# Start-up rearranged: the transposed ids are evacuated by two engines, their DRAM round trip moves to the Activation queue, and the W_top1 split and first moves are reordered

A Trainium2 kernel in raw Bass, reviewed for correctness before it was run.

## The reference

~~~python
import numpy as np
import jax
import jax.numpy as jnp
def _softmax(x, axis=-1):
    return jax.nn.softmax(x, axis=axis)
def _gelu(x):
    return jax.nn.gelu(x, approximate=True)
def _silu(x):
    return jax.nn.silu(x)
def _sigmoid(x):
    return jax.nn.sigmoid(x)
def _layernorm(x, axis=-1, eps=1e-05):
    m = jnp.mean(x, axis=axis, keepdims=True)
    v = jnp.var(x, axis=axis, keepdims=True)
    return (x - m) / jnp.sqrt(v + eps)
def _scatter_add(tgt, idx, src, axis=0):
    return tgt.at[idx].add(src)
def _segment_sum(src, seg, n):
    return jax.ops.segment_sum(src, seg, n)
kernel_name = 'mk_dlrm_tower_d1_rec_r8_87a5d5'
def setup_inputs(seed: int=0):
    np.random.seed(seed)
    _w = jnp.asarray
    def _rec_inputs():
        import jax
        import jax.numpy as jnp
        _tk = jax.random.key(seed)
        dense_ctx = jax.random.normal(jax.random.fold_in(_tk, 190), (2048, 16), jnp.float32)
        ids = jnp.stack([jax.random.randint(jax.random.fold_in(_tk, 200 + f), (2048,), 0, v, jnp.int32) for f, v in enumerate([1250, 1250, 1250, 12500, 125000, 1250, 125000, 1000, 1000, 1000, 125000, 1000, 1000, 1250, 1250, 1000, 1250, 1000, 1000, 12500, 1000, 1250, 1000, 1250, 1000, 1000, 12500, 1000, 1000, 1250, 1250, 1250])], axis=1)
        tbl_0 = 0.05 * jax.random.normal(jax.random.fold_in(_tk, 500 + 0), (1250, 64), jnp.float32)
        tbl_1 = 0.05 * jax.random.normal(jax.random.fold_in(_tk, 500 + 1), (1250, 64), jnp.float32)
        tbl_2 = 0.05 * jax.random.normal(jax.random.fold_in(_tk, 500 + 2), (1250, 64), jnp.float32)
        tbl_3 = 0.05 * jax.random.normal(jax.random.fold_in(_tk, 500 + 3), (12500, 64), jnp.float32)
        tbl_4 = 0.05 * jax.random.normal(jax.random.fold_in(_tk, 500 + 4), (125000, 64), jnp.float32)
        tbl_5 = 0.05 * jax.random.normal(jax.random.fold_in(_tk, 500 + 5), (1250, 64), jnp.float32)
        tbl_6 = 0.05 * jax.random.normal(jax.random.fold_in(_tk, 500 + 6), (125000, 64), jnp.float32)
        tbl_7 = 0.05 * jax.random.normal(jax.random.fold_in(_tk, 500 + 7), (1000, 64), jnp.float32)
        tbl_8 = 0.05 * jax.random.normal(jax.random.fold_in(_tk, 500 + 8), (1000, 64), jnp.float32)
        tbl_9 = 0.05 * jax.random.normal(jax.random.fold_in(_tk, 500 + 9), (1000, 64), jnp.float32)
        tbl_10 = 0.05 * jax.random.normal(jax.random.fold_in(_tk, 500 + 10), (125000, 64), jnp.float32)
        tbl_11 = 0.05 * jax.random.normal(jax.random.fold_in(_tk, 500 + 11), (1000, 64), jnp.float32)
        tbl_12 = 0.05 * jax.random.normal(jax.random.fold_in(_tk, 500 + 12), (1000, 64), jnp.float32)
        tbl_13 = 0.05 * jax.random.normal(jax.random.fold_in(_tk, 500 + 13), (1250, 64), jnp.float32)
        tbl_14 = 0.05 * jax.random.normal(jax.random.fold_in(_tk, 500 + 14), (1250, 64), jnp.float32)
        tbl_15 = 0.05 * jax.random.normal(jax.random.fold_in(_tk, 500 + 15), (1000, 64), jnp.float32)
        tbl_16 = 0.05 * jax.random.normal(jax.random.fold_in(_tk, 500 + 16), (1250, 64), jnp.float32)
        tbl_17 = 0.05 * jax.random.normal(jax.random.fold_in(_tk, 500 + 17), (1000, 64), jnp.float32)
        tbl_18 = 0.05 * jax.random.normal(jax.random.fold_in(_tk, 500 + 18), (1000, 64), jnp.float32)
        tbl_19 = 0.05 * jax.random.normal(jax.random.fold_in(_tk, 500 + 19), (12500, 64), jnp.float32)
        tbl_20 = 0.05 * jax.random.normal(jax.random.fold_in(_tk, 500 + 20), (1000, 64), jnp.float32)
        tbl_21 = 0.05 * jax.random.normal(jax.random.fold_in(_tk, 500 + 21), (1250, 64), jnp.float32)
        tbl_22 = 0.05 * jax.random.normal(jax.random.fold_in(_tk, 500 + 22), (1000, 64), jnp.float32)
        tbl_23 = 0.05 * jax.random.normal(jax.random.fold_in(_tk, 500 + 23), (1250, 64), jnp.float32)
        tbl_24 = 0.05 * jax.random.normal(jax.random.fold_in(_tk, 500 + 24), (1000, 64), jnp.float32)
        tbl_25 = 0.05 * jax.random.normal(jax.random.fold_in(_tk, 500 + 25), (1000, 64), jnp.float32)
        tbl_26 = 0.05 * jax.random.normal(jax.random.fold_in(_tk, 500 + 26), (12500, 64), jnp.float32)
        tbl_27 = 0.05 * jax.random.normal(jax.random.fold_in(_tk, 500 + 27), (1000, 64), jnp.float32)
        tbl_28 = 0.05 * jax.random.normal(jax.random.fold_in(_tk, 500 + 28), (1000, 64), jnp.float32)
        tbl_29 = 0.05 * jax.random.normal(jax.random.fold_in(_tk, 500 + 29), (1250, 64), jnp.float32)
        tbl_30 = 0.05 * jax.random.normal(jax.random.fold_in(_tk, 500 + 30), (1250, 64), jnp.float32)
        tbl_31 = 0.05 * jax.random.normal(jax.random.fold_in(_tk, 500 + 31), (1250, 64), jnp.float32)
        _rk = jax.random.fold_in(_tk, 7)
        W_top1 = 0.0441942 * jax.random.normal(jax.random.fold_in(_tk, 801), (512, 512), jnp.float32)
        W_top2 = 0.0441942 * jax.random.normal(jax.random.fold_in(_tk, 802), (512, 256), jnp.float32)
        W_top3 = 0.0625 * jax.random.normal(jax.random.fold_in(_tk, 803), (256, 1), jnp.float32)
        b_top1 = jnp.zeros((512,), jnp.float32)
        b_top2 = jnp.zeros((256,), jnp.float32)
        return (dense_ctx, ids, tbl_0, tbl_1, tbl_2, tbl_3, tbl_4, tbl_5, tbl_6, tbl_7, tbl_8, tbl_9, tbl_10, tbl_11, tbl_12, tbl_13, tbl_14, tbl_15, tbl_16, tbl_17, tbl_18, tbl_19, tbl_20, tbl_21, tbl_22, tbl_23, tbl_24, tbl_25, tbl_26, tbl_27, tbl_28, tbl_29, tbl_30, tbl_31, W_top1, b_top1, W_top2, b_top2, W_top3)
    dense_ctx, ids, tbl_0, tbl_1, tbl_2, tbl_3, tbl_4, tbl_5, tbl_6, tbl_7, tbl_8, tbl_9, tbl_10, tbl_11, tbl_12, tbl_13, tbl_14, tbl_15, tbl_16, tbl_17, tbl_18, tbl_19, tbl_20, tbl_21, tbl_22, tbl_23, tbl_24, tbl_25, tbl_26, tbl_27, tbl_28, tbl_29, tbl_30, tbl_31, W_top1, b_top1, W_top2, b_top2, W_top3 = _rec_inputs()
    def _L0_rec_setup():
        import jax, jax.numpy as jnp
        import numpy as np
        NUM_FIELDS = 32
        key = jax.random.key(seed)
        x = jax.random.normal(key, (2048, NUM_FIELDS, 64), dtype=jnp.float32)
        return {'x': x}
    _L0_rec_all = _L0_rec_setup()
    _L0_rec_in = {k: v for k, v in _L0_rec_all.items() if k in ()}
    del _L0_rec_all
    return {'dense_ctx': dense_ctx, 'ids': ids, 'tbl_0': tbl_0, 'tbl_1': tbl_1, 'tbl_2': tbl_2, 'tbl_3': tbl_3, 'tbl_4': tbl_4, 'tbl_5': tbl_5, 'tbl_6': tbl_6, 'tbl_7': tbl_7, 'tbl_8': tbl_8, 'tbl_9': tbl_9, 'tbl_10': tbl_10, 'tbl_11': tbl_11, 'tbl_12': tbl_12, 'tbl_13': tbl_13, 'tbl_14': tbl_14, 'tbl_15': tbl_15, 'tbl_16': tbl_16, 'tbl_17': tbl_17, 'tbl_18': tbl_18, 'tbl_19': tbl_19, 'tbl_20': tbl_20, 'tbl_21': tbl_21, 'tbl_22': tbl_22, 'tbl_23': tbl_23, 'tbl_24': tbl_24, 'tbl_25': tbl_25, 'tbl_26': tbl_26, 'tbl_27': tbl_27, 'tbl_28': tbl_28, 'tbl_29': tbl_29, 'tbl_30': tbl_30, 'tbl_31': tbl_31, 'W_top1': W_top1, 'b_top1': b_top1, 'W_top2': W_top2, 'b_top2': b_top2, 'W_top3': W_top3}
def reference(dense_ctx, ids, tbl_0, tbl_1, tbl_2, tbl_3, tbl_4, tbl_5, tbl_6, tbl_7, tbl_8, tbl_9, tbl_10, tbl_11, tbl_12, tbl_13, tbl_14, tbl_15, tbl_16, tbl_17, tbl_18, tbl_19, tbl_20, tbl_21, tbl_22, tbl_23, tbl_24, tbl_25, tbl_26, tbl_27, tbl_28, tbl_29, tbl_30, tbl_31, W_top1, b_top1, W_top2, b_top2, W_top3):
    import jax
    import jax.numpy as jnp
    def _L0_rec_ref(x):
        import jax, jax.numpy as jnp
        import numpy as np
        NUM_FIELDS = 32
        n = x.shape[1]
        gram = jnp.einsum('bnd,bmd->bnm', x, x)
        rows, cols = jnp.triu_indices(n, k=1)
        inner_product = gram[:, rows, cols][..., None]
        return inner_product
    e = jnp.stack([tbl_0[ids[:, 0]], tbl_1[ids[:, 1]], tbl_2[ids[:, 2]], tbl_3[ids[:, 3]], tbl_4[ids[:, 4]], tbl_5[ids[:, 5]], tbl_6[ids[:, 6]], tbl_7[ids[:, 7]], tbl_8[ids[:, 8]], tbl_9[ids[:, 9]], tbl_10[ids[:, 10]], tbl_11[ids[:, 11]], tbl_12[ids[:, 12]], tbl_13[ids[:, 13]], tbl_14[ids[:, 14]], tbl_15[ids[:, 15]], tbl_16[ids[:, 16]], tbl_17[ids[:, 17]], tbl_18[ids[:, 18]], tbl_19[ids[:, 19]], tbl_20[ids[:, 20]], tbl_21[ids[:, 21]], tbl_22[ids[:, 22]], tbl_23[ids[:, 23]], tbl_24[ids[:, 24]], tbl_25[ids[:, 25]], tbl_26[ids[:, 26]], tbl_27[ids[:, 27]], tbl_28[ids[:, 28]], tbl_29[ids[:, 29]], tbl_30[ids[:, 30]], tbl_31[ids[:, 31]]], axis=1)
    z = _L0_rec_ref(e)
    z = z.reshape(z.shape[0], -1)
    h = jnp.concatenate([z, dense_ctx], axis=1)
    h = jnp.maximum(h @ W_top1 + b_top1, 0.0)
    h = jnp.maximum(h @ W_top2 + b_top2, 0.0)
    y = h @ W_top3
    return y
_drawn_inputs = setup_inputs
def setup_inputs(seed=0):
    import zlib
    import numpy as np
    out = dict(_drawn_inputs(seed))
    spreads = {'b_top1': (0.0, 0.1), 'b_top2': (0.0, 0.1)}
    factors = {}
    for name, (base, spread) in spreads.items():
        noise = np.random.default_rng([zlib.crc32(name.encode()), seed]).standard_normal(out[name].shape)
        drawn = base * np.exp(spread * noise) if base else spread * noise
        out[name] = jnp.asarray(drawn.astype(out[name].dtype))
    for name, factor in factors.items():
        out[name] = (out[name] * factor).astype(out[name].dtype)
    return out
~~~

## The kernel before

This version passed the check below.

~~~python
from contextlib import ExitStack
import concourse.bass as bass
from concourse import mybir
F32 = mybir.dt.float32
F32R = mybir.dt.float32r
F16 = mybir.dt.float16
I32 = mybir.dt.int32
ALU = mybir.AluOpType
ACT = mybir.ActivationFunctionType
BATCH, FIELDS, DIM, CTX = 2048, 32, 64, 16
P = 128
UNIT = 2 * P
UNITS = BATCH // UNIT
SELECTED = [7, 8, 9, 11, 12, 15, 17, 18, 20, 22, 24, 25]
GATHERED = [f for f in range(FIELDS) if f not in SELECTED]
N_SEL, N_GAT = len(SELECTED), len(GATHERED)
KROWS = 125
PARTS = 2
RING = 4
SEL_BANK = 2
STAGES = N_SEL // SEL_BANK
GAT_BANK = 4
Q = 4
CH = FIELDS // Q
ROUNDS = 2
PER_ROUND = 32 // ROUNDS
H1, H2 = 512, 256
J1, J2 = H1 // P, H2 // P
def grouped(fields, size):
    return [fields[i:i + size] for i in range(0, len(fields), size)]
def runs(fields):
    out, i = [], 0
    while i < len(fields):
        k = i + 1
        step = fields[k] - fields[i] if k < len(fields) else 1
        while k < len(fields) and fields[k] - fields[k - 1] == step:
            k += 1
        out.append((i, fields[i], step, k - i))
        i = k
    return out
SEL_GROUPS, GAT_GROUPS = grouped(SELECTED, SEL_BANK), grouped(GATHERED, GAT_BANK)
NS = len(SEL_GROUPS)
NG = len(GAT_GROUPS) + 1
GROUPS = NS + NG
AHEAD = RING // SEL_BANK
assert GROUPS % 2 == 0 or UNITS % 2 == 0
def pair_row(n, m):
    return n * (2 * FIELDS - 1 - n) // 2 + m - n - 1
W1_LOADS = 1 + sum(((n + 1) % CH > 0) + (-(-(n + 1) // CH) < Q) for n in range(FIELDS - 1))
def bank_of(b, g):
    return (b * GROUPS + g) % 2
def dlrm_tower_kernel(nc, dense_ctx, ids, tables, w1, b1, w2, b2, w3, out):
    chunks = [tables[f].shape[0] // KROWS for f in SELECTED]
    first_chunk = [sum(chunks[:i]) for i in range(N_SEL)]
    most = max(chunks)
    stage_chunks = [(first_chunk[SEL_BANK * g], sum(chunks[SEL_BANK * g:SEL_BANK * (g + 1)])) for g in range(STAGES)]
    with ExitStack() as ctx:
        def sb(name, shape, dt):
            return ctx.enter_context(nc.sbuf_tensor(name, shape, dt))
        def psum(name, shape, dt):
            return ctx.enter_context(nc.psum_tensor(name, shape, dt))
        def sem(name):
            return ctx.enter_context(nc.semaphore(name))
        ident = sb("ident", [P, P], F32)
        row_ids = {c: sb(f"row_ids{c}", [P, c], F32) for c in sorted(set(chunks))}
        ids_sel = sb("ids_sel", [P, BATCH // P, N_SEL], F32)
        ids_t = sb("ids_t", [N_SEL, BATCH], F16)
        ids_unit = [sb(f"ids_unit{b}", [P, 2, FIELDS], I32) for b in range(2)]
        ctx_unit = [sb(f"ctx_unit{b}", [P, 2, 32], F32) for b in range(2)]
        ids_wide = [sb(f"ids_wide{b}", [P, N_SEL, UNIT], F16) for b in range(2)]
        tabs = sb("tabs", [KROWS, sum(chunks), PARTS, DIM], F32R)
        onehot = [sb(f"onehot{r}", [KROWS, most, UNIT], F32R) for r in range(RING)]
        rows0 = sb("rows0", [P, N_GAT, 2, DIM], F32)
        rows1_prods = sb("rows1_prods", [P, N_GAT * 2 * DIM + CH * UNIT], F32)
        rows = [rows0[:], rows1_prods[:, 0:N_GAT * 2 * DIM].rearrange("p (k h d) -> p k h d", k=N_GAT, h=2)]
        prods = rows1_prods[:, N_GAT * 2 * DIM:].rearrange("p (c s) -> p c s", c=CH)
        moved = [sb(f"moved{b}", [P, SEL_BANK, P], F32) for b in range(2)]
        vecs = sb("vecs", [P, P, FIELDS], F32)
        prods_hi = sb("prods_hi", [P, CH, UNIT], F32R)
        prods_lo = sb("prods_lo", [P, CH, UNIT], F32R)
        w1_hi = sb("w1_hi", [P, CH, H1], F32R)
        w1_lo = sb("w1_lo", [P, CH, H1], F32R)
        w2_sb = sb("w2_sb", [P, J1, H2], F32)
        w3_sb = sb("w3_sb", [P, J2], F32)
        b1_sb = sb("b1_sb", [P, J1], F32)
        b2_sb = sb("b2_sb", [P, J2], F32)
        h1 = sb("h1", [P, J1, UNIT], F32)
        h2_ids = sb("h2_ids", [P, 4 * UNIT], F32)
        h2 = h2_ids[:, 0:J2 * UNIT].rearrange("p (j s) -> p j s", j=J2)
        ids_all = h2_ids[:, J2 * UNIT:].bitcast(I32).rearrange("p (t f) -> p t f", f=FIELDS)
        y = [sb(f"y{b}", [1, UNIT], F32) for b in range(2)]
        w1_stage = rows1_prods[:, 0:CH * H1].rearrange("p (c j) -> p c j", c=CH)
        stage = [h1[0:KROWS].rearrange("p j s -> p (j s)").rearrange("p (k d) -> p k d", d=DIM),
                 h2_ids[0:KROWS].rearrange("p (k d) -> p k d", d=DIM)]
        assert max(k for _, k in stage_chunks) * DIM <= J1 * UNIT
        vecs_ps = psum("vecs_ps", [P, 2, 512], F32)
        prods_ps = psum("prods_ps", [P, ROUNDS, 2, PER_ROUND, FIELDS], F32)
        h1_ps = psum("h1_ps", [P, J1, UNIT], F32)
        h2_ps = prods_ps[:, 0, 0, :, :].rearrange("p i m -> p (i m)").rearrange("p (j s) -> p j s", j=J2)
        y_ps = prods_ps[0:1, 0, 1, 0:UNIT // FIELDS, :].rearrange("p i m -> p (i m)")
        idt_ps = prods_ps[0:N_SEL].rearrange("p r h i m -> p (r h i m)")
        def sel_bank(bank):
            return vecs_ps[:, bank, :].rearrange("p (k h s) -> p k h s", k=SEL_BANK, h=2)
        def gat_bank(bank):
            return vecs_ps[:, bank, :].rearrange("p (k s) -> p k s", k=GAT_BANK)
        def of_round(t, r):
            return t.rearrange("p c (x i) -> p c x i", i=32)[:, :, :, PER_ROUND * r:PER_ROUND * (r + 1)]
        ids_scratch = nc.dram_tensor("ids_scratch", (N_SEL, BATCH), F16, kind="Internal").ap()
        ids_all_in = sem("ids_all_in")
        ids_in = [sem(f"ids_in{b}") for b in range(2)]
        ctx_in = [sem(f"ctx_in{b}") for b in range(2)]
        wide_in = [sem(f"wide_in{b}") for b in range(2)]
        stage_in = [sem(f"stage_in{b}") for b in range(2)]
        scratch_out = sem("scratch_out")
        w1_in = sem("w1_in")
        w_in = sem("w_in")
        rows_in = [sem(f"rows_in{b}") for b in range(2)]
        y_out = [sem(f"y_out{b}") for b in range(2)]
        ident_zero = sem("ident_zero")
        ident_ready = sem("ident_ready")
        row_ids_ready = sem("row_ids_ready")
        w1_zero = sem("w1_zero")
        ctx_zero = sem("ctx_zero")
        ids_float = sem("ids_float")
        ids_turned = sem("ids_turned")
        ids_t_ready = sem("ids_t_ready")
        tabs_hi_ready = sem("tabs_hi_ready")
        tabs_ready = sem("tabs_ready")
        w1_hi_ready = sem("w1_hi_ready")
        w1_ready = sem("w1_ready")
        onehot_ready = sem("onehot_ready")
        first_used = sem("first_used")
        group_full = sem("group_full")
        moved_ready = sem("moved_ready")
        sel_emptied = sem("sel_emptied")
        gat_emptied = sem("gat_emptied")
        gram_full = sem("gram_full")
        prods_step = sem("prods_step")
        hi_ready = sem("hi_ready")
        lo_ready = sem("lo_ready")
        h1_full = sem("h1_full")
        h1_ready = sem("h1_ready")
        h2_full = sem("h2_full")
        h2_ready = sem("h2_ready")
        y_full = sem("y_full")
        y_free = sem("y_free")
        y_ready = sem("y_ready")
        passed = {e: sem(f"passed_{e}") for e in ("pe", "pool", "sp")}
        block = ctx.enter_context(nc.Block())
        @block.sync
        def _(sp):
            def load_unit(n, b):
                sp.dma_start(ids_unit[b][:], ids[bass.ds(n * UNIT, UNIT), :].rearrange("(h p) f -> p h f", p=P))\
                  .then_inc(ids_in[b], 16)
                sp.dma_start(ctx_unit[b][:, :, 0:CTX],
                             dense_ctx[bass.ds(n * UNIT, UNIT), :].rearrange("(h p) f -> p h f", p=P))\
                  .then_inc(ctx_in[b], 16)
            def load_wide(n, b):
                sp.dma_start(ids_wide[b][:], ids_scratch[:, bass.ds(n * UNIT, UNIT)].partition_broadcast(P))\
                  .then_inc(wide_in[b], 16)
            def load_w1(n):
                q = (n + 1) // CH
                m = n + 1
                if m % CH:
                    sp.dma_start(w1_stage[32 * q + n:32 * q + n + 1, m - CH * q:CH, :],
                                 w1[pair_row(n, m):pair_row(n, m) + CH * (q + 1) - m, :]
                                 .rearrange("(a k) j -> a k j", a=1)).then_inc(w1_in, 16)
                    q += 1
                if q < Q:
                    m = CH * q
                    sp.dma_start(w1_stage[32 * q + n:P:32, :, :],
                                 w1[pair_row(n, m):pair_row(n, m) + CH * (Q - q), :]
                                 .rearrange("(q k) j -> q k j", k=CH)).then_inc(w1_in, 16)
            sp.sem_inc(y_free, 2)
            sp.dma_start(ids_all, ids.rearrange("(t p) f -> p t f", p=P)).then_inc(ids_all_in, 16)
            sp.wait_ge(ctx_zero, 2)
            load_unit(0, 0)
            sp.wait_ge(w1_zero, 1)
            sp.dma_start(w1_stage[0:CTX, 0, :], w1[FIELDS * (FIELDS - 1) // 2:, :]).then_inc(w1_in, 16)
            for n in range(8):
                load_w1(n)
            sp.wait_ge(ids_t_ready, 1)
            sp.dma_start(ids_scratch, ids_t[:]).then_inc(scratch_out, 16)
            for n in range(8, 12):
                load_w1(n)
            sp.wait_ge(scratch_out, 16)
            load_wide(0, 0)
            for n in range(12, FIELDS - 1):
                load_w1(n)
            load_wide(1, 1)
            load_unit(1, 1)
            sp.dma_start(b1_sb[:], b1.rearrange("(c p) -> p c", p=P), allow_slow_non_contiguous=True)\
              .then_inc(w_in, 16)
            sp.dma_start(b2_sb[:], b2.rearrange("(c p) -> p c", p=P), allow_slow_non_contiguous=True)\
              .then_inc(w_in, 16)
            sp.dma_start(w3_sb[:], w3.rearrange("(c p) a -> p (c a)", p=P), allow_slow_non_contiguous=True)\
              .then_inc(w_in, 16)
            sp.dma_start(w2_sb[:], w2.rearrange("(c p) j -> p c j", p=P)).then_inc(w_in, 16)
            def load_next(n, i, b):
                sp.wait_ge(rows_in[b], 16 * 2 * N_GAT * (i + 1))
                sp.sem_inc(passed["sp"], 1)
                sp.wait_ge(group_full, GROUPS * (n + 2))
                sp.sem_inc(passed["sp"], 1)
                load_unit(n + 2, b)
                sp.wait_ge(onehot_ready, N_SEL * (n + 1))
                sp.sem_inc(passed["sp"], 1)
                load_wide(n + 2, b)
            def store(n, i, b):
                sp.wait_ge(y_ready, n + 2)
                sp.sem_inc(passed["sp"], 1)
                sp.dma_start(out[bass.ds(n * UNIT, UNIT), :].rearrange("s a -> a s"), y[b][:]).then_inc(y_out[b], 16)
                sp.wait_ge(y_out[b], 16 * (i + 1))
                sp.sem_inc(y_free, 1)
            load_next(0, 0, 0)
            with sp.Fori(0, UNITS // 2 - 2) as i:
                load_next(2 * i + 1, i, 1)
                store(2 * i, i, 0)
                load_next(2 * i + 2, i + 1, 0)
                store(2 * i + 1, i, 1)
            load_next(UNITS - 3, UNITS // 2 - 2, 1)
            for n in range(UNITS - 4, UNITS):
                store(n, n // 2, n % 2)
        @block.gpsimd
        def _(pool):
            nc.gpsimd.memset(w1_stage, 0.0).then_inc(w1_zero, 1)
            nc.gpsimd.memset(ident[:], 0.0).then_inc(ident_zero, 1)
            pool.wait_ge(ident_zero, 1)
            nc.gpsimd.affine_select(out=ident[:], in_=ident[:], compare_op=ALU.not_equal, fill=1.0, base=0,
                                    pattern=[[-1, P]], channel_multiplier=1).then_inc(ident_ready, 1)
            for c, t in row_ids.items():
                nc.gpsimd.iota(t[:], pattern=[[1, c]], base=0, channel_multiplier=c,
                               allow_small_or_imprecise_dtypes=True).then_inc(row_ids_ready, 1)
            def gather(i, b):
                pool.wait_ge(ids_in[b], 16 * (i + 1))
                pool.wait_ge(gat_emptied, NG * (2 * i + b + 1))
                pool.sem_inc(passed["pool"], 1)
                for k, f in enumerate(GATHERED):
                    for h in range(2):
                        nc.gpsimd.indirect_dma_start(
                            out=rows[b][:, k, h, :], out_offset=None, in_=tables[f],
                            in_offset=bass.IndirectOffsetOnAxis(ap=ids_unit[b][:, h, f:f + 1], axis=0))\
                          .then_inc(rows_in[b], 16)
            gather(0, 0)
            pool.wait_ge(w1_ready, 1)
            gather(0, 1)
            with pool.Fori(1, UNITS // 2) as i:
                for b in range(2):
                    gather(i, b)
        @block.scalar
        def _(act):
            act.sem_inc(gat_emptied, 2 * NG)
            act.sem_inc(y_ready, 1)
            def gathered(n, b):
                for g, fields in enumerate(GAT_GROUPS):
                    act.wait_ge(group_full, GROUPS * (n + 1) + NS + g + 1)
                    bank = gat_bank(bank_of(b, NS + g))
                    for at, f, step_, count in runs(fields):
                        last = nc.scalar.copy(
                            vecs[:, :, f:f + step_ * (count - 1) + 1:step_].rearrange("p s f -> p f s"),
                            bank[:, at:at + count, :])
                    last.then_inc(gat_emptied, 1)
            def move(n, g, b):
                act.wait_ge(group_full, GROUPS * (n + 1) + g + 1)
                bank = bank_of(b, g)
                nc.scalar.copy(moved[bank][0:DIM], sel_bank(bank)[DIM:P, :, 0, :])
                nc.scalar.copy(moved[bank][DIM:P], sel_bank(bank)[0:DIM, :, 1, :]).then_inc(moved_ready, 1)
            def products(n, r, s):
                if s == 0:
                    act.wait_ge(gram_full, ROUNDS * n + r + 1)
                for q in range(Q):
                    c0 = 1 if q == 0 else 0
                    nc.scalar.copy(
                        of_round(prods[32 * q:32 * q + 32, c0:CH, :], r)
                        .rearrange("p c (h s) i -> p h s i c", h=2)[:, :, s],
                        prods_ps[32 * s:32 * s + 32, r, :, :, CH * q + c0:CH * q + CH])\
                      .then_inc(prods_step, 1)
            def high(n):
                act.wait_ge(prods_step, ROUNDS * Q * Q * (n + 1))
                nc.scalar.copy(prods_hi[:], prods).then_inc(hi_ready, 1)
            def layer1(n, half):
                act.wait_ge(h1_full, 2 * n + half + 1)
                for j in range(2 * half, 2 * half + 2):
                    nc.scalar.activation(h1[:, j, :], h1_ps[:, j, :], ACT.Relu, bias=b1_sb[:, j:j + 1])\
                      .then_inc(h1_ready, 1)
            def layers23(n, b):
                act.wait_ge(h2_full, n + 1)
                for j in range(J2):
                    nc.scalar.activation(h2[:, j, :], h2_ps[:, j, :], ACT.Relu, bias=b2_sb[:, j:j + 1])\
                      .then_inc(h2_ready, 1)
                act.wait_ge(y_full, n + 1)
                act.wait_ge(y_free, n + 1)
                nc.scalar.copy(y[b][:], y_ps).then_inc(y_ready, 1)
            def vectors(n, b):
                gathered(n, b)
                act.wait_ge(group_full, GROUPS * (n + 2))
                act.wait_ge(lo_ready, n + 1)
                bank = bank_of(b, GROUPS - 1)
                nc.scalar.copy(prods[0:32, 0, :], vecs_ps[0:32, bank, 0:UNIT]).then_inc(gat_emptied, 1)
            def step(n, b, before):
                vectors(n, b)
                for g in range(2):
                    move(n + 1, g, 1 - b)
                for r in range(ROUNDS):
                    for s in range(Q):
                        products(n, r, s)
                if before:
                    layer1(n - 1, 0)
                for g in range(2, NS - 2):
                    move(n + 1, g, 1 - b)
                if before:
                    layer1(n - 1, 1)
                high(n)
                for g in range(NS - 2, NS):
                    move(n + 1, g, 1 - b)
                if before:
                    layers23(n - 1, 1 - b)
            def load_stage(g):
                for k in range(SEL_BANK * g, SEL_BANK * (g + 1)):
                    at = first_chunk[k] - stage_chunks[g][0]
                    act.dma_start(stage[g % 2][:, at:at + chunks[k], :],
                                  tables[SELECTED[k]].rearrange("(p c) d -> p c d", c=chunks[k]))\
                       .then_inc(stage_in[g % 2], 16)
            def high_tables(g):
                act.wait_ge(stage_in[g % 2], 16 * SEL_BANK * (g // 2 + 1))
                c0, k = stage_chunks[g]
                nc.scalar.copy(tabs[:, c0:c0 + k, 0, :], stage[g % 2][:, 0:k, :]).then_inc(tabs_hi_ready, 1)
            load_stage(0)
            act.wait_ge(ids_float, 1)
            load_stage(1)
            for g in range(STAGES):
                high_tables(g)
                if g >= 1 and g + 1 < STAGES:
                    act.wait_ge(tabs_ready, g)
                    load_stage(g + 1)
                if g >= STAGES // 2:
                    move(0, g - STAGES // 2, 0)
            for g in range(STAGES - STAGES // 2, STAGES // 2 + 1):
                move(0, g, 0)
            act.wait_ge(w1_in, 16 * W1_LOADS)
            nc.scalar.copy(w1_hi[:], w1_stage).then_inc(w1_hi_ready, 1)
            act.wait_ge(w_in, 16 * 4)
            for g in range(STAGES // 2 + 1, NS):
                move(0, g, 0)
            step(0, 0, False)
            with act.Fori(0, UNITS // 2 - 1) as i:
                step(2 * i + 1, 1, True)
                step(2 * i + 2, 0, True)
            for half in range(2):
                layer1(UNITS - 2, half)
            layers23(UNITS - 2, 0)
            vectors(UNITS - 1, 1)
            for r in range(ROUNDS):
                for s in range(Q):
                    products(UNITS - 1, r, s)
            high(UNITS - 1)
            for half in range(2):
                layer1(UNITS - 1, half)
            layers23(UNITS - 1, 1)
        @block.vector
        def _(dve):
            dve.sem_inc(lo_ready, 1)
            for b in range(2):
                nc.vector.memset(ctx_unit[b][:], 0.0).then_inc(ctx_zero, 1)
            dve.wait_ge(ids_all_in, 16)
            for at, f, step_, count in runs(SELECTED):
                last = nc.vector.tensor_copy(ids_sel[:, :, at:at + count],
                                             ids_all[:, :, f:f + step_ * (count - 1) + 1:step_])
            last.then_inc(ids_float, 1)
            def low_tables(g):
                c0, k = stage_chunks[g]
                dve.wait_ge(tabs_hi_ready, g + 1)
                nc.vector.tensor_tensor(tabs[:, c0:c0 + k, 1, :], stage[g % 2][:, 0:k, :],
                                        tabs[:, c0:c0 + k, 0, :].bitcast(F32), ALU.subtract).then_inc(tabs_ready, 1)
            def one_hot(n, k, b):
                before = k - RING if k >= RING else N_SEL - 1 - (N_SEL - 1 - k) % RING
                units, g = (n + 1 if k >= RING else n), before // SEL_BANK
                if before % SEL_BANK == 0:
                    dve.wait_ge(first_used, NS * units + g + 1)
                else:
                    dve.wait_ge(group_full, GROUPS * units + g + 1)
                for c in range(chunks[k]):
                    last = nc.vector.tensor_scalar(onehot[k % RING][:, c, :], ids_wide[b][0:KROWS, k, :],
                                                   row_ids[chunks[k]][0:KROWS, c:c + 1], None, ALU.is_equal)
                last.then_inc(onehot_ready, 1)
            def one_hots(n, ks, b):
                for k in ks:
                    one_hot(n, k, b)
            def add(n, g, b):
                dve.wait_ge(moved_ready, NS * n + g + 1)
                bank = bank_of(b, g)
                (_, f, step_, count), = runs(SEL_GROUPS[g])
                for h in range(2):
                    half = slice(DIM * h, DIM * h + DIM)
                    last = nc.vector.tensor_tensor(
                        vecs[half, :, f:f + step_ * (count - 1) + 1:step_].rearrange("p s f -> p f s"),
                        sel_bank(bank)[half, :, h, :], moved[bank][half], ALU.add)
                last.then_inc(sel_emptied, 1)
            def low(n):
                dve.wait_ge(hi_ready, n + 1)
                nc.vector.tensor_tensor(prods_lo[:], prods, prods_hi[:].bitcast(F32), ALU.subtract)\
                  .then_inc(lo_ready, 1)
            def pair(n, g, b):
                one_hots(n, range(SEL_BANK * g, SEL_BANK * (g + 1)), b)
            def step(n, i1, b):
                dve.wait_ge(wide_in[1 - b], 16 * (i1 + 1))
                for g in range(AHEAD):
                    pair(n + 1, g, 1 - b)
                for g in range(2):
                    pair(n + 1, g + AHEAD, 1 - b)
                dve.wait_ge(gram_full, ROUNDS * (n + 1))
                for g in range(2):
                    add(n + 1, g, 1 - b)
                for g in range(2, NS - AHEAD):
                    pair(n + 1, g + AHEAD, 1 - b)
                    add(n + 1, g, 1 - b)
                low(n)
                for g in range(NS - AHEAD, NS):
                    add(n + 1, g, 1 - b)
            dve.wait_ge(ids_turned, 1)
            nc.vector.tensor_copy(ids_t[:], idt_ps).then_inc(ids_t_ready, 1)
            for g in range(2):
                low_tables(g)
            dve.wait_ge(row_ids_ready, len(row_ids))
            dve.wait_ge(wide_in[0], 16)
            for g in range(NS):
                pair(0, g, 0)
                if g + 2 < STAGES:
                    low_tables(g + 2)
                if g >= AHEAD:
                    add(0, g - AHEAD, 0)
            dve.wait_ge(w1_hi_ready, 1)
            nc.vector.tensor_tensor(w1_lo[:], w1_stage, w1_hi[:].bitcast(F32), ALU.subtract).then_inc(w1_ready, 1)
            for g in range(NS - AHEAD, NS):
                add(0, g, 0)
            step(0, 0, 0)
            with dve.Fori(0, UNITS // 2 - 1) as i:
                step(2 * i + 1, i + 1, 1)
                step(2 * i + 2, i + 1, 0)
            low(UNITS - 1)
        @block.tensor
        def _(pe):
            pe.sem_inc(first_used, NS)
            pe.sem_inc(group_full, GROUPS)
            def select(n, groups, b):
                for _ in select_steps(n, groups, b):
                    pass
            def select_steps(n, groups, b):
                for g in groups:
                    if g < 2:
                        pe.wait_ge(gat_emptied, NG * (n + 2) - 1 + g)
                    else:
                        pe.wait_ge(sel_emptied, NS * n + g - 1)
                    for at in range(SEL_BANK):
                        k = SEL_BANK * g + at
                        pe.wait_ge(onehot_ready, N_SEL * n + k + 1)
                        for c in range(chunks[k]):
                            last = nc.tensor.matmul(
                                vecs_ps[:, bank_of(b, g), UNIT * at:UNIT * (at + 1)],
                                tabs[:, first_chunk[k] + c, :, :].rearrange("p a d -> p (a d)"),
                                onehot[k % RING][:, c, :], start=(c == 0), stop=(c == chunks[k] - 1),
                                skip_group_check=True)
                            if c == chunks[k] - 1:
                                last.then_inc(first_used if at < SEL_BANK - 1 else group_full, 1)
                            yield
            def turn(n, i, b):
                pe.wait_ge(rows_in[b], 16 * 2 * N_GAT * (i + 1))
                for x in range(NG):
                    if x < 2:
                        pe.wait_ge(sel_emptied, NS * (n + 1) - 1 + x)
                    else:
                        pe.wait_ge(gat_emptied, NG * (n + 2) + x - 1)
                    bank = bank_of(b, NS + x)
                    if x == NG - 1:
                        pe.wait_ge(ctx_in[b], 16 * (i + 1))
                        for h in range(2):
                            last = nc.tensor.transpose(gat_bank(bank)[0:32, h, :], ctx_unit[b][:, h, :], ident[:])
                    else:
                        for at in range(len(GAT_GROUPS[x])):
                            last = nc.tensor.transpose(
                                gat_bank(bank)[:, at, :],
                                rows[b][:, GAT_BANK * x + at, :, :].rearrange("p h d -> p (h d)"), ident[:])
                    last.then_inc(group_full, 1)
            def gram(n, r, outs=0, between=(), each=0):
                between = iter(between)
                if r == 0:
                    pe.wait_ge(gat_emptied, NG * (n + 3))
                    pe.wait_ge(sel_emptied, NS * (n + 1))
                    if not isinstance(n, int) or n > 0:
                        pe.wait_ge(y_ready, outs)
                    pe.sem_inc(passed["pe"], 1)
                for i in range(PER_ROUND):
                    for h in range(2):
                        for s in range(Q):
                            v = vecs[DIM * h:DIM * h + DIM, 32 * s + PER_ROUND * r + i, :]
                            last = nc.tensor.matmul(prods_ps[32 * s:32 * s + 32, r, h, i, :], v, v, start=True, stop=True,
                                                    skip_group_check=True)
                    if i == PER_ROUND - 1:
                        last.then_inc(gram_full, 1)
                    for _ in range(each):
                        next(between, None)
                for _ in between:
                    pass
            def layer1(n, half):
                for _ in layer1_steps(n, half):
                    pass
            def layer1_steps(n, half):
                if half == 0:
                    pe.wait_ge(lo_ready, n + 2)
                for j in range(2 * half, 2 * half + 2):
                    block_j = slice(P * j, P * j + P)
                    for c in range(CH):
                        terms = ((w1_hi, prods_hi), (w1_hi, prods_lo), (w1_lo, prods_hi))
                        for t, (w, z) in enumerate(terms):
                            last = nc.tensor.matmul(h1_ps[:, j, :], w[:, c, block_j], z[:, c, :],
                                                    start=(c == 0 and t == 0),
                                                    stop=(c == CH - 1 and t == len(terms) - 1))
                            if j == 2 * half + 1 and c == CH - 1 and t == len(terms) - 1:
                                last.then_inc(h1_full, 1)
                            yield
            def layers23(n, grams):
                pe.wait_ge(prods_step, Q * Q * (ROUNDS * grams - 1))
                for j in range(J1):
                    pe.wait_ge(h1_ready, J1 * n + j + 1)
                    for o in range(J2):
                        last = nc.tensor.matmul(h2_ps[:, o, :], w2_sb[:, j, P * o:P * o + P], h1[:, j, :],
                                                start=(j == 0 and o == 0), stop=(j == J1 - 1), skip_group_check=True)
                last.then_inc(h2_full, 1)
                for o in range(J2):
                    pe.wait_ge(h2_ready, J2 * n + o + 1)
                    last = nc.tensor.matmul(y_ps, w3_sb[:, o:o + 1], h2[:, o, :], start=(o == 0), stop=(o == J2 - 1))
                last.then_inc(y_full, 1)
            pe.wait_ge(ident_ready, 1)
            pe.wait_ge(ids_float, 1)
            for t in range(BATCH // P):
                last = nc.tensor.transpose(idt_ps[:, P * t:P * t + P], ids_sel[:, t, :], ident[:])
            last.then_inc(ids_turned, 1)
            for g in range(NS):
                pe.wait_ge(tabs_ready, g + 1)
                select(0, [g], 0)
            pe.wait_ge(ids_t_ready, 1)
            pe.wait_ge(w1_ready, 1)
            pe.wait_ge(w_in, 16 * 4)
            def step(n, i, b, before):
                turn(n, i, b)
                gram(n, 0, n, select_steps(n + 1, range(2), 1 - b), 2)
                gram(n, 1, n, layer1_steps(n - 1, 0) if before else (), 3)
                select(n + 1, range(2, NS - 2), 1 - b)
                if before:
                    layer1(n - 1, 1)
                select(n + 1, range(NS - 2, NS), 1 - b)
                if before:
                    layers23(n - 1, n + 1)
            step(0, 0, 0, False)
            with pe.Fori(0, UNITS // 2 - 1) as i:
                step(2 * i + 1, i, 1, True)
                step(2 * i + 2, i + 1, 0, True)
            for half in range(2):
                layer1(UNITS - 2, half)
            layers23(UNITS - 2, UNITS - 1)
            turn(UNITS - 1, UNITS // 2 - 1, 1)
            for r in range(ROUNDS):
                gram(UNITS - 1, r, UNITS)
            for half in range(2):
                layer1(UNITS - 1, half)
            layers23(UNITS - 1, UNITS)
_INS = ["dense_ctx", "ids"] + [f"tbl_{f}" for f in range(FIELDS)] + ["W_top1", "b_top1", "W_top2", "b_top2", "W_top3"]
def kernel(**inputs):
    import numpy as _np
    import concourse.bacc as _bacc
    from concourse import mybir as _mybir
    from concourse.bass_utils import run_bass_kernel_spmd as _run
    nc = _bacc.Bacc("TRN2", target_bir_lowering=False, num_devices=1)
    arrays, args = {}, {}
    for name in _INS:
        a = _np.ascontiguousarray(inputs[name])
        arrays[f"in_{name}_dram"] = a
        args[name] = nc.dram_tensor(f"in_{name}_dram", a.shape, _mybir.dt.from_np(a.dtype), kind="ExternalInput").ap()
    out = nc.dram_tensor("out_0_dram", (BATCH, 1), _mybir.dt.float32, kind="ExternalOutput").ap()
    dlrm_tower_kernel(nc, args["dense_ctx"], args["ids"], [args[f"tbl_{f}"] for f in range(FIELDS)], args["W_top1"],
                      args["b_top1"], args["W_top2"], args["b_top2"], args["W_top3"], out)
    r = _run(nc, [arrays], core_ids=[0])
    return r.results[0]["out_0_dram"]
~~~

## The change

The change shortens the preamble before the first one-hot. The Vector and Scalar engines each copy half of the transposed ids out of PSUM. The Activation queue then writes the scratch tensor and broadcasts the first unit's ids, so that traffic no longer waits among the SP queue's W_top1 loads. The low part of W_top1 is computed one group earlier on the Vector engine, so the second gather and the first `turn` can begin sooner.

~~~diff
--- before.py
+++ after.py
@@ -176,18 +176,11 @@
             sp.wait_ge(ctx_zero, 2)
             load_unit(0, 0)
             sp.wait_ge(w1_zero, 1)
             sp.dma_start(w1_stage[0:CTX, 0, :], w1[FIELDS * (FIELDS - 1) // 2:, :]).then_inc(w1_in, 16)
-            for n in range(8):
-                load_w1(n)
-            sp.wait_ge(ids_t_ready, 1)
-            sp.dma_start(ids_scratch, ids_t[:]).then_inc(scratch_out, 16)
-            for n in range(8, 12):
+            for n in range(FIELDS - 1):
                 load_w1(n)
             sp.wait_ge(scratch_out, 16)
-            load_wide(0, 0)
-            for n in range(12, FIELDS - 1):
-                load_w1(n)
             load_wide(1, 1)
             load_unit(1, 1)
             sp.dma_start(b1_sb[:], b1.rearrange("(c p) -> p c", p=P), allow_slow_non_contiguous=True)\
               .then_inc(w_in, 16)
@@ -326,21 +319,27 @@
                 nc.scalar.copy(tabs[:, c0:c0 + k, 0, :], stage[g % 2][:, 0:k, :]).then_inc(tabs_hi_ready, 1)
             load_stage(0)
             act.wait_ge(ids_float, 1)
             load_stage(1)
+            act.wait_ge(ids_turned, 1)
+            nc.scalar.copy(ids_t[:, BATCH // 2:], idt_ps[:, BATCH // 2:]).then_inc(ids_t_ready, 1)
+            act.wait_ge(ids_t_ready, 2)
+            act.dma_start(ids_scratch, ids_t[:]).then_inc(scratch_out, 16)
             for g in range(STAGES):
                 high_tables(g)
+                if g == 0:
+                    act.wait_ge(scratch_out, 16)
+                    act.dma_start(ids_wide[0][:], ids_scratch[:, 0:UNIT].partition_broadcast(P))\
+                       .then_inc(wide_in[0], 16)
                 if g >= 1 and g + 1 < STAGES:
                     act.wait_ge(tabs_ready, g)
                     load_stage(g + 1)
                 if g >= STAGES // 2:
                     move(0, g - STAGES // 2, 0)
-            for g in range(STAGES - STAGES // 2, STAGES // 2 + 1):
-                move(0, g, 0)
             act.wait_ge(w1_in, 16 * W1_LOADS)
             nc.scalar.copy(w1_hi[:], w1_stage).then_inc(w1_hi_ready, 1)
             act.wait_ge(w_in, 16 * 4)
-            for g in range(STAGES // 2 + 1, NS):
+            for g in range(STAGES - STAGES // 2, NS):
                 move(0, g, 0)
             step(0, 0, False)
             with act.Fori(0, UNITS // 2 - 1) as i:
                 step(2 * i + 1, 1, True)
@@ -416,9 +415,9 @@
                 low(n)
                 for g in range(NS - AHEAD, NS):
                     add(n + 1, g, 1 - b)
             dve.wait_ge(ids_turned, 1)
-            nc.vector.tensor_copy(ids_t[:], idt_ps).then_inc(ids_t_ready, 1)
+            nc.vector.tensor_copy(ids_t[:, 0:BATCH // 2], idt_ps[:, 0:BATCH // 2]).then_inc(ids_t_ready, 1)
             for g in range(2):
                 low_tables(g)
             dve.wait_ge(row_ids_ready, len(row_ids))
             dve.wait_ge(wide_in[0], 16)
@@ -427,10 +426,12 @@
                 if g + 2 < STAGES:
                     low_tables(g + 2)
                 if g >= AHEAD:
                     add(0, g - AHEAD, 0)
-            dve.wait_ge(w1_hi_ready, 1)
-            nc.vector.tensor_tensor(w1_lo[:], w1_stage, w1_hi[:].bitcast(F32), ALU.subtract).then_inc(w1_ready, 1)
+                if g == NS - 2:
+                    dve.wait_ge(w1_hi_ready, 1)
+                    nc.vector.tensor_tensor(w1_lo[:], w1_stage, w1_hi[:].bitcast(F32), ALU.subtract)\
+                      .then_inc(w1_ready, 1)
             for g in range(NS - AHEAD, NS):
                 add(0, g, 0)
             step(0, 0, 0)
             with dve.Fori(0, UNITS // 2 - 1) as i:
@@ -536,9 +537,9 @@
             last.then_inc(ids_turned, 1)
             for g in range(NS):
                 pe.wait_ge(tabs_ready, g + 1)
                 select(0, [g], 0)
-            pe.wait_ge(ids_t_ready, 1)
+            pe.wait_ge(ids_t_ready, 2)
             pe.wait_ge(w1_ready, 1)
             pe.wait_ge(w_in, 16 * 4)
             def step(n, i, b, before):
                 turn(n, i, b)
~~~

## The check

The check is the build for the chip, then a run in the instruction-level simulator with its race detector on. The run must end, and the outputs must be finite and agree with the reference within bounds. The ways it can end:

A. it passes
B. a data race: two accesses to the same memory (SBUF, PSUM or DRAM) that nothing orders, a PSUM bank conflict among them
C. a semaphore race: a wait that different increments can meet, or an increment or clear that is not ordered with a wait and can change what the wait sees
D. deadlock or hang: instructions wait on each other for ever, whether the build finds the cycle, the simulator stops, or the run times out
E. NaN or inf turns up in an output or on the way
F. wrong values: finite, but they differ from the reference by more than the check allows
G. a read of memory that was never written or still holds another tile's data, or an access out of bounds
H. the build refuses the kernel: no space, an operand or instruction that the hardware rules do not allow, or a check of the builder such as low-precision accumulation
I. the chip stops the program with an error

## The review, before the run

**Split of `ids_t` (new sharing).** Both copies follow `wait_ge(ids_turned, 1)`, which rides on the last of 16 in-order transposes. `prods_ps` holds 2·2·16·32 = 2048 fp32 per partition, which is four banks. Columns 0:1024 are its first two banks (DVE) and 1024:2048 its last two (ACT), so the readers share no bank. Meanwhile PE writes only `vecs_ps`. The halves cover all of `ids_t`. Selected ids are below 1000, so fp16 is exact on either engine.

**`ids_t_ready`.** There are two increments, one per engine, in no fixed order. Both waits ask for the total: `act.wait_ge(ids_t_ready, 2)` before the scratch DMA, and `pe.wait_ge(ids_t_ready, 2)` before `gram` overwrites `prods_ps`. The old SP wait for 1 is gone, so no wait can be met by only one half.

**`ids_scratch`.** It is written once, +16 on `scratch_out`. The ACT broadcast and SP's `load_wide(1, 1)` each wait for 16.

**`wide_in[0]` and `ids_wide[0]` (two issuing queues).** ACT adds the first 16. DVE waits for 16 before any one-hot. SP's next write is `load_wide(2, 0)`, after `sp.wait_ge(onehot_ready, N_SEL * (n + 1))`, which is 12. The twelfth increment follows DVE's wait, so the ACT transfer has landed first and the increments cannot mix. In-loop waits stay at 16·(i+2).

**Early deadlock.** ACT now blocks on `ids_turned`. That needs `ident_ready` (Pool), `ids_float` (DVE) and the `ids_all` load (SP), none of which needs anything later from ACT. ACT then needs DVE's half, which needs only `ids_turned`. DVE's `low_tables(0)` waits for `high_tables(0)`, which ACT reaches next. SP issues its 53 W1 loads with only `w1_zero` before them.

**Deadlock in the reordered groups.**
- ACT performs moves 0, 1, 2 in trips 3, 4, 5, then `w1_hi`, then `w_in`, then moves 3, 4, 5. `range(STAGES - STAGES // 2, NS)` is 3..5, so each move occurs once.
- `low_tables(4)` in DVE trip 2 needs `high_tables(4)`, which follows move 0. Move 0 needs PE group 0 only, and `pair(0, 0)` is done.
- Move 2 needs `group_full` 15. PE group 2 needs `sel_emptied` 1, from `add(0, 0)` in DVE trip 2.
- DVE trip 4 does `pair(0, 4)` (`first_used` 9, `group_full` 15) and `add(0, 2)` (`moved_ready` 3), then waits for `w1_hi_ready`. ACT gives that after move 2 and `w1_in`, with nothing further from DVE.
- Move 3 needs group 3, whose `sel_emptied` 2 and one-hots 6 and 7 are done. `pair(0, 5)` needs `first_used` 10 and `group_full` 16, and `add(0, 3)` needs `moved_ready` 4. These close without a cycle.
- `w_in` 64 comes from SP after `scratch_out`, which does not depend on the moves.

**`w1_stage` reuse.** It spans floats 0:4096 of `rows1_prods`. The second `rows` buffer is 0:2560 and `prods` is 2560:4608. Pool waits for `w1_ready` before `gather(0, 1)`. ACT first writes `prods` after `group_full` 24, which PE raises only after its own `w1_ready` wait. DVE's `w1_lo` still follows ACT's `w1_hi`, which waited for all of `w1_in`. Issuing the subtraction earlier breaks none of these.

**`moved` and the stage buffers.** `move(0, 3)` rewrites `moved[1]` after group 3, which waits for `add(0, 1)`. `load_stage(g + 1)` keeps its `tabs_ready` wait, and `load_stage(1)` over `ids_all` keeps `ids_float`.

**Build and numerics.** The ACT broadcast has the same 128×12×256 fp16 shape as the removed one, without a cast, so it suits HWDGE as the Trainium skill's "DMA: Bandwidth & Descriptors" page describes. Arithmetic is unchanged.

The least trusted place is `wide_in[0]`, raised from two DMA queues, together with `ids_t_ready`, raised by two engines. A checker wanting one producer per semaphore could object, but the waits and orderings are sound.

A 0.89, B 0.03, C 0.03, D 0.02, E 0.003, F 0.01, G 0.005, H 0.01, I 0.002

Forecast: A

## The result

The version passed the check.

## Which parts matter

Each of these was run through the same check:

- the change without its part at lines 180 to 189 (from `for n in range(8):`) of the kernel before: failed with a semaphore race ("SemaphoreRace: SP (I-75) waits for semaphore $123 ids_t_ready >= 1, which can be met by DVE (I-1247) (incremented it to 1) and also by Activation (I-786) (incremented it to 2): on hardware the wait may pass after either.")
- the change without its part at lines 330 to 332 (from `for g in range(STAGES):`) of the kernel before: deadlocked ("DeadlockException: Deadlock detected! / simulate(): machine quiescent with 37 timeline(s) still parked — deadlock: /   core 0 I-112: parked on SemWait { wait: SyncWait { sync_type: semaphore, id: 109, ant_name: Some("scratch_out"), wait_mode: sem_ge_imm, wait_value: Some(16), wait_reg: None }, receive_overhead_ns: 0 }")
- the change without its part at lines 431 to 540 (from `dve.wait_ge(w1_hi_ready, 1)`) of the kernel before: passed the check

## Why

**Evacuating the ids.** PE's last transpose carries `last.then_inc(ids_turned, 1)`, and both readers wait for it. DVE copies `ids_t[:, 0:BATCH // 2]` and ACT copies `ids_t[:, BATCH // 2:]`, so their writes are disjoint. `prods_ps` holds 2048 fp32 per partition, four banks of 512. DVE reads the first two and ACT the last two. A split inside a bank would have put two engines on one bank (not run).

**`ids_t_ready`.** Two engines add 1 each, and neither add is ordered before the other. `act.wait_ge(ids_t_ready, 2)` asks for the sum, so it covers DVE's half and ACT's own copy before `act.dma_start(ids_scratch, ids_t[:])`. A wait for 1 at such a point says only that some half is written.

The run with SP's old lines kept shows this. It failed on `SP (I-75) waits for semaphore $123 ids_t_ready >= 1`, which either engine's increment can meet. Removing that wait was therefore part of making the split correct.

**PE's wait.** PE also went from 1 to 2, yet the run without lines 431 to 540, which puts `pe.wait_ge(ids_t_ready, 1)` back, passed. The code gives a reason. Before that line PE has passed `pe.wait_ge(tabs_ready, g + 1)`. DVE raises `tabs_ready` in `low_tables`, after its own half in program order. `low_tables` also waits for `tabs_hi_ready`, which ACT raises in `high_tables`, after its own half. So both increments precede PE's wait whichever came first, and the wait is redundant at 1 or 2. SP had no such path.

**The scratch round trip.** ACT is now the only issuer of the scratch write, and two waits for `scratch_out` 16 stand behind it: ACT's before the broadcast and SP's before `load_wide(1, 1)`. With lines 330 to 332 left out, the run deadlocked on `scratch_out` at 16. In code order SP issues its `W_top1` loads and then reaches `sp.wait_ge(scratch_out, 16)`. With ACT's insertions gone, no instruction on any engine raises that semaphore. This is a missing producer, not a cycle. DVE's `dve.wait_ge(wide_in[0], 16)` would have lost its first producer too.

**`wide_in[0]` from two queues.** ACT adds the first 16. DVE waits for it before any one-hot. SP's next addition, `load_wide(2, 0)`, follows `onehot_ready` at 12, which DVE reaches only after that wait. The two DMAs are never in flight together. Issuing the SP load without that chain would let increments of two DMAs mix in one wait (not run).

**Reordered groups.** ACT does moves 0, 1 and 2 inside its stage loop, then `w1_hi`, then moves 3 to 5. DVE asks for `w1_hi_ready` in its trip `g == NS - 2`, after `add(0, 2)`, which needs no move later than move 2. ACT's `w1_hi` needs move 2 and the 53 loads, and nothing later from DVE. Asking for `w1_hi_ready` before `add(0, 0)` would have closed a cycle, because group 2 needs that add before move 2 can run (not run). The passing run without lines 431 to 540 also shows that placing `w1_lo` earlier is not needed to pass the check.

**Not settled.** PE's threshold and the place of `w1_lo` were left out together, so neither was tried alone. The two ACT insertions were also left out together. ACT's new move order has no run of its own. No run gives a time.

## On a chip

The pass does not show that the start-up is shorter, since no time is printed. The concurrent DVE and ACT reads of `idt_ps` do not collide on a chip as long as they stay in different banks: the collision rule comes from the Trainium skill's "PSUM — Partial Sum Buffer" page and the bank split from the code's shapes. No chip run is shown.

## The review in hindsight

The review was right. The step that decided it was "There are two increments, one per engine, in no fixed order. Both waits ask for the total", together with "The old SP wait for 1 is gone". The run that keeps SP's wait failed on exactly that point.

One step could have gone further. The review was right that both waits ask for the total, but it did not say that PE's wait is redundant. The run with PE back at 1 passed, and following `tabs_ready` back through `low_tables` and `high_tables` would have shown that both increments already precede it.

One detail was loose: it wrote "SP issues its 53 W1 loads with only `w1_zero` before them", although `sp.wait_ge(ctx_zero, 2)` stands earlier. DVE meets that one with two memsets at its start, so the conclusion is unaffected.

Its worry that a checker might want one producer per semaphore was not borne out. Two producers were accepted, and the objection was to a threshold that either could meet.

## What to carry to other kernels

When one producer of a semaphore is split into two engines, visit every wait on it. A wait below the total may be met by either increment; look for an order of the increments with each other or before the wait, and for which half the waiter needs. When an instruction that raises a semaphore moves to another engine, check that each remaining wait still has exactly the producer it counts on, because a wait left without one parks for ever. A left-out part that still passes may mark a redundant wait, a reordering not needed for correctness, or something the check did not exercise; trace the ordering path to see which.
